# A change to a kernel

A Trainium2 kernel in Tile. Each change is traced through the code before it is run; then its result is given, and at the end why.

## The kernel

This version passes the check below.

~~~python
from contextlib import ExitStack
import concourse.bass as bass
import concourse.tile as tile
from concourse import mybir
from concourse.ap import dram_disjoint_views
from concourse.masks import make_identity
from concourse._compat import with_exitstack
F32 = mybir.dt.float32
U8 = mybir.dt.uint8
I32 = mybir.dt.int32
AF = mybir.ActivationFunctionType
OP = mybir.AluOpType
AX = mybir.AxisListType
P = 128
SLOPE = 0.2
EPS = 1e-5
TINY = 1e-37
HEADS = [8, 4, 1, 8]
SELF = [True, True, False, False]
ELU = [False, True, True, False]
BANK = 512
KMAX = 40
SEGS = 16
CAPS = [36, 25, 23, 22, 21, 21, 20, 20, 19, 19, 18, 18, 17, 17, 17, 16, 16, 15, 15, 15, 14, 14, 13, 13, 12, 11]
BOOST = 4096.0
FAR = -30000.0
ROW = 528
GROUP = 4
@with_exitstack
def tile_gat_dense(ctx: ExitStack, tc: tile.TileContext, x, adjT, ws, avs, out):
    nc = tc.nc
    N, F = adjT.shape[0], x.shape[1]
    NT = (N + P - 1) // P
    KC = F // P
    NL = len(HEADS)
    HF = F // 2
    def rows(t):
        return min(P, N - t * P)
    def width(blks):
        return len(blks) * P
    def split(n):
        cuts = [(NT * i + n - 1) // n for i in range(n + 1)]
        return [list(range(a, b)) for a, b in zip(cuts, cuts[1:])]
    EARLY = 11
    CHUNKS = [split(2), split(2), split(6), split(2)]
    WMAX = max(len(b) for c in CHUNKS for b in c) * P
    const = ctx.enter_context(tc.tile_pool(name="const", bufs=1))
    wpool = ctx.enter_context(tc.tile_pool(name="wpool", bufs=1))
    vpool = ctx.enter_context(tc.tile_pool(name="vpool", bufs=NT + EARLY))
    cpool = ctx.enter_context(tc.tile_pool(name="cpool", bufs=2))
    xpool = ctx.enter_context(tc.tile_pool(name="xpool", bufs=15))
    apool = ctx.enter_context(tc.tile_pool(name="apool", bufs=3))
    mpool = ctx.enter_context(tc.tile_pool(name="mpool", bufs=4))
    epool = ctx.enter_context(tc.tile_pool(name="epool", bufs=3))
    work = ctx.enter_context(tc.tile_pool(name="work", bufs=2))
    small = ctx.enter_context(tc.tile_pool(name="small", bufs=4))
    dram = ctx.enter_context(tc.tile_pool(name="dram", bufs=1, space=bass.MemoryType.DRAM))
    ps_o = ctx.enter_context(tc.tile_pool(name="ps_o", bufs=5, space=bass.MemoryType.PSUM))
    ps_t = ctx.enter_context(tc.tile_pool(name="ps_t", bufs=1, space=bass.MemoryType.PSUM))
    ps_v = ctx.enter_context(tc.tile_pool(name="ps_v", bufs=1, space=bass.MemoryType.PSUM))
    ident = const.tile([P, P], F32, name="ident")
    make_identity(nc, ident)
    minus_half = const.tile([P, 1], F32, name="minus_half")
    nc.gpsimd.memset(minus_half, -0.5)
    ones = const.tile([P, 1], F32, name="ones")
    nc.gpsimd.memset(ones, 1.0)
    loops_d = [dram.tile([rows(t), NT * P], U8, name=f"loops_{t}") for t in range(NT)]
    plain_d = [dram.tile([rows(t), NT * P], U8, name=f"plain_{t}") for t in range(NT)]
    x_d = [[x[t * P:t * P + rows(t), :] for t in range(NT)]]
    for l in range(1, NL):
        x_d.append([dram.tile([rows(t), F], F32, name=f"x_{l}_{t}") for t in range(NT)])
    x_d.append([out[t * P:t * P + rows(t), :] for t in range(NT)])
    def first_mask(t, blks):
        p, c0, wd = rows(t), blks[0] * P, width(blks)
        a = epool.tile([P, WMAX], I32, name="a", tag="e")
        real = min(N - c0, wd)
        nc.sync.dma_start(a[:p, :real], adjT[t * P:t * P + p, c0:c0 + real])
        m = mpool.tile([P, WMAX], U8, name="m")
        nc.vector.tensor_scalar(m[:p, :real], a[:p, :real], 0.0, None, OP.is_gt)
        if real < wd:
            nc.gpsimd.memset(m[:p, real:wd], 1)
        if t in blks:
            d0 = t * P - c0
            dg = work.tile([P, P], U8, name="dg")
            nc.vector.tensor_copy(dg[:p, :p], m[:p, d0:d0 + p])
            loop = work.tile([P, P], F32, name="loop")
            nc.vector.tensor_tensor(loop[:p, :p], a[:p, d0:d0 + p], ident[:p, :p], OP.add)
            nc.vector.tensor_scalar(m[:p, d0:d0 + p], loop[:p, :p], 0.0, None, OP.is_gt)
            nc.sync.dma_start(plain_d[t][:, t * P:t * P + p], dg[:p, :p])
            if d0:
                nc.sync.dma_start(plain_d[t][:, c0:t * P], m[:p, :d0])
            if d0 + p < wd:
                nc.sync.dma_start(plain_d[t][:, t * P + p:c0 + wd], m[:p, d0 + p:wd])
        else:
            nc.sync.dma_start(plain_d[t][:, c0:c0 + wd], m[:p, :wd])
        nc.sync.dma_start(loops_d[t][:, c0:c0 + wd], m[:p, :wd])
        return m
    def load_mask(l, t, blks):
        p, c0, wd = rows(t), blks[0] * P, width(blks)
        m = mpool.tile([P, WMAX], U8, name="m")
        nc.sync.dma_start(m[:p, :wd], (loops_d if SELF[l] else plain_d)[t][:, c0:c0 + wd])
        return m
    class Layer:
        def __init__(self, l):
            self.l, self.H, self.D = l, HEADS[l], F // HEADS[l]
            H, D = self.H, self.D
            self.DV = D + 1 if H > 1 else D
            self.w = wpool.tile([P, KC, 2, HF + 8], F32, name="w")
            for s in range(2):
                nc.scalar.dma_start(self.w[:, :, s, :HF],
                                    ws[l][:, s * HF:(s + 1) * HF].rearrange("(k p) n -> p k n", p=P))
            for s in range(2):
                av = work.tile([P, F], F32, name="av", tag="xn")
                nc.scalar.dma_start(av, bass.AP(tensor=avs[l].tensor, offset=avs[l].offset + s * F,
                                                ap=[[0, P], [1, F]]))
                for k in range(KC):
                    prod = work.tile([P, F], F32, name="prod", tag="y")
                    nc.vector.tensor_mul(prod.rearrange("p (s n) -> p s n", s=2),
                                         self.w[:, k, :, :HF],
                                         av.rearrange("p (s n) -> p s n", s=2))
                    nc.vector.tensor_reduce(self.w[:, k, s, HF:HF + H],
                                            prod.rearrange("p (h d) -> p h d", d=D), AX.X, OP.add)
            self.ab = cpool.tile([P, NT, 2, 8], F32, name="ab")
            nc.gpsimd.memset(self.ab, 0.0)
            self.c = cpool.tile([P, NT, 8], F32, name="c")
            self.hs = cpool.tile([P, NT, KC], F32, name="hs")
            self.aT = dram.tile([NT * H, P], F32, name=f"aT_{l}")
            self.vs = [None] * NT
        def project(self, t, xt):
            l, H, D, p = self.l, self.H, self.D, rows(t)
            st = small.tile([P, nc.vector.BN_STATS_DIM], F32, name="st")
            nc.vector.bn_stats(st[:p], xt[:p])
            mv = small.tile([P, nc.vector.BN_AGGR_DIM], F32, name="mv")
            nc.vector.bn_aggr(mv[:p], st[:p])
            ve = small.tile([P, 1], F32, name="ve")
            nc.gpsimd.tensor_scalar_add(ve[:p], mv[:p, 1:2], EPS)
            rstd = small.tile([P, 1], F32, name="rstd")
            nc.gpsimd.tensor_tensor(rstd[:p], ve[:p], minus_half[:p], OP.pow)
            xn = work.tile([P, F], F32, name="xn")
            nc.vector.tensor_scalar(xn[:p], xt[:p], mv[:p, 0:1], rstd[:p], OP.subtract, OP.mult)
            pt = ps_t.tile([P, KC, P], F32, name="pt")
            for k in range(KC):
                nc.tensor.transpose(pt[:, k, :p], xn[:p, k * P:(k + 1) * P], ident[:p, :p])
            hT = work.tile([P, KC, P], F32, name="hT")
            nc.scalar.activation(hT[:, :, :p], pt[:, :, :p], AF.Relu)
            if not SELF[l]:
                nc.vector.tensor_reduce(self.hs[:, t, :], hT[:, :, :p], AX.X, OP.add)
            pv = ps_v.tile([P, 2, BANK], F32, name="pv")
            for s in range(2):
                for k in range(KC):
                    nc.tensor.matmul(pv[:p, s, :HF + H], hT[:, k, :p], self.w[:, k, s, :HF + H],
                                     start=(k == 0), stop=(k == KC - 1))
            nc.scalar.activation(self.c[:p, t, :H], pv[:p, 1, HF:HF + H], AF.Exp, scale=SLOPE)
            nc.scalar.activation(self.ab[:p, t, :, :H], pv[:p, :, HF:HF + H], AF.Exp, scale=1.0 - SLOPE)
            v = vpool.tile([P, 9 * 65], F32, name="v")
            if H == 1:
                nc.vector.tensor_scalar(v[:p, :F].rearrange("p (s n) -> p s n", s=2), pv[:p, :, :HF],
                                        self.c[:p, t, 0:1], None, OP.mult)
            else:
                vh = v[:p, :H * (D + 1)].rearrange("p (h d) -> p h d", h=H)
                nc.vector.tensor_tensor(
                    vh[:, :, :D].rearrange("p (s h) d -> p s h d", s=2),
                    pv[:p, :, :HF].rearrange("p s (h d) -> p s h d", d=D),
                    self.c[:p, t, :H].rearrange("p (s h) -> p s h", s=2).unsqueeze(3)
                    .to_broadcast([p, 2, H // 2, D]), OP.mult)
                nc.gpsimd.tensor_copy(vh[:, :, D], self.c[:p, t, :H])
                if H == 8:
                    nc.gpsimd.memset(v[:, H * (D + 1):], 0.0)
            self.vs[t] = v
        def targets(self, tiles):
            H = self.H
            n = len(tiles) * H
            flat = work.tile([P, P], F32, name="flat")
            nc.gpsimd.tensor_copy(flat[:, :n].rearrange("p (t h) -> p t h", h=H),
                                  self.ab[:, tiles[0]:tiles[-1] + 1, 0, :H])
            pt = ps_t.tile([P, KC, P], F32, name="pt")
            nc.tensor.transpose(pt[:n, 0, :], flat[:, :n], ident)
            aTs = work.tile([P, P], F32, name="aTs")
            nc.vector.tensor_copy(aTs[:n], pt[:n, 0, :])
            nc.sync.dma_start(self.aT[tiles[0] * H:tiles[0] * H + n, :], aTs[:n])
        def target_row(self, h, blks):
            a = apool.tile([P, WMAX], F32, name="arow")
            src = bass.AP(tensor=self.aT.tensor, offset=self.aT.offset + (blks[0] * self.H + h) * P,
                          ap=[[0, P], [self.H * P, len(blks)], [1, P]])
            nc.sync.dma_start(a[:, :len(blks) * P].rearrange("p (t n) -> p t n", n=P), src)
            return a
        def mean(self):
            hm = small.tile([P, KC], F32, name="hm")
            nc.vector.tensor_reduce(hm, self.hs.rearrange("p t k -> p k t"), AX.X, OP.add)
            nc.vector.tensor_scalar(hm, hm, 1.0 / N, None, OP.mult)
            pv = ps_v.tile([P, 2, BANK], F32, name="pv")
            for s in range(2):
                for k in range(KC):
                    nc.tensor.matmul(pv[:, s, :HF], hm[:, k:k + 1].to_broadcast([P, P]),
                                     self.w[:, k, s, :HF], start=(k == 0), stop=(k == KC - 1))
            mean = cpool.tile([P, F], F32, name="mean", bufs=1)
            nc.vector.tensor_copy(mean.rearrange("p (s n) -> p s n", s=2), pv[:, :, :HF])
            return mean
    def twice(ap, gap):
        return bass.AP(tensor=ap.tensor, offset=ap.offset,
                       ap=[list(ap.ap[0]), [gap, 2], list(ap.ap[-1])])
    def elu(y, r, wd):
        neg = work.tile([P, F], F32, name="neg", bufs=1)
        nc.vector.tensor_scalar_min(neg[:r, :wd], y[:r, :wd], 0.0)
        th = work.tile([P, F], F32, name="th", bufs=1)
        nc.scalar.activation(th[:r, :wd], neg[:r, :wd], AF.Tanh, scale=0.5)
        nc.scalar.activation(neg[:r, :wd], neg[:r, :wd], AF.Exp)
        nc.vector.scalar_tensor_tensor(th[:r, :wd], neg[:r, :wd], 1.0, th[:r, :wd], OP.add, OP.mult)
        nc.vector.scalar_tensor_tensor(y[:r, :wd], y[:r, :wd], 0.0, th[:r, :wd], OP.max, OP.add)
    def attend(L, blks, heads, per_bank, xs, us, mean, first):
        l, H, D, DV = L.l, L.H, L.D, L.DV
        wd = width(blks)
        arows = [L.target_row(h, blks) for h in heads]
        every = [(h, b) for h in heads for b in blks]
        slots = [every[i:i + per_bank] for i in range(0, len(every), per_bank)]
        po = [ps_o.tile([P, BANK], F32, name="po") for _ in slots]
        where = {hb: (o, i * DV) for o, s in zip(po, slots) for i, hb in enumerate(s)}
        acc = None
        if H == 1:
            acc = work.tile([P, 5 * P], F32, name="acc", bufs=1)
            nc.gpsimd.memset(acc[:, :wd], 0.0)
        for t in range(NT):
            p = rows(t)
            m = first_mask(t, blks) if first else load_mask(l, t, blks)
            for h, arow in zip(heads, arows):
                e = epool.tile([P, WMAX], F32, name="e")
                nc.scalar.activation(e[:p, :wd], arow[:p, :wd], AF.Relu, bias=-1.0,
                                     scale=L.ab[:p, t, 1, h:h + 1])
                nc.vector.scalar_tensor_tensor(e[:p, :wd], e[:p, :wd], 1.0, m[:p, :wd], OP.add, OP.mult)
                if acc is not None:
                    nc.vector.scalar_tensor_tensor(acc[:p, :wd], e[:p, :wd], L.c[:p, t, h:h + 1],
                                                   acc[:p, :wd], OP.mult, OP.add)
                for b in blks:
                    o, o0 = where[h, b]
                    e0 = (b - blks[0]) * P
                    dst, mov = o[:, o0:o0 + DV], L.vs[t][:p, h * DV:(h + 1) * DV]
                    if H == 8:
                        dst = twice(dst, per_bank * DV - o0)
                        mov = twice(mov, (H - h) * DV)
                    nc.tensor.matmul(dst, e[:p, e0:e0 + P], mov,
                                     start=(t == 0 and o0 == 0), stop=(t == NT - 1),
                                     skip_group_check=True)
        den1 = None
        if acc is not None:
            den1 = ps_v.tile([P, 2, BANK], F32, name="pv")
            for i, b in enumerate(blks):
                nc.tensor.matmul(den1[:, 0, i:i + 1], acc[:, i * P:(i + 1) * P], ones, start=(i == 0),
                                 stop=True, skip_group_check=True)
        for o, slot in zip(po, slots):
            n = len(slot)
            if den1 is not None:
                i0 = slot[0][1] - blks[0]
                den = den1[:, 0, i0:i0 + n]
            else:
                den = o[:, :n * DV].rearrange("p (b d) -> p b d", d=DV)[:, :, D]
            rden = small.tile([P, 8], F32, name="rden")
            if SELF[l]:
                nc.vector.reciprocal(rden[:, :n], den)
            else:
                for i, (h, b) in enumerate(slot):
                    if h == 0:
                        nc.vector.tensor_scalar(us[b][:rows(b)], den[:rows(b), i:i + 1], 0.0, None, OP.is_equal)
                nc.vector.tensor_scalar_max(rden[:, :n], den, TINY)
                nc.vector.reciprocal(rden[:, :n], rden[:, :n])
            for i, (h, b) in enumerate(slot):
                r = rows(b)
                xc = xs[b][:r, h * D:(h + 1) * D]
                num = o[:r, i * DV:i * DV + D]
                if ELU[l]:
                    y = work.tile([P, F], F32, name="y")
                    nc.vector.tensor_scalar(y[:r, :D], num, rden[:r, i:i + 1], None, OP.mult)
                    if not SELF[l]:
                        nc.vector.scalar_tensor_tensor(y[:r, :D], mean[:r, h * D:(h + 1) * D], us[b][:r],
                                                       y[:r, :D], OP.mult, OP.add)
                    elu(y, r, D)
                    nc.vector.tensor_add(xc, xc, y[:r, :D])
                else:
                    nc.vector.scalar_tensor_tensor(xc, num, rden[:r, i:i + 1], xc, OP.mult, OP.add)
    def load_x(l, t):
        xt = xpool.tile([P, F], F32, name="xt")
        nc.sync.dma_start(xt[:rows(t)], x_d[l][t])
        return xt
    L = Layer(0)
    for tiles in CHUNKS[0]:
        for t in tiles:
            L.project(t, load_x(0, t))
        L.targets(tiles)
    for l in range(NL):
        H = L.H
        nxt = Layer(l + 1) if l + 1 < NL else None
        mean = None if SELF[l] else L.mean()
        group = 2 if H == 8 else 1
        per_bank = BANK // L.DV - (1 if H == 8 else 0)
        late = []
        for ci, blks in enumerate(CHUNKS[l]):
            xs = {b: load_x(l, b) for b in blks}
            us = {b: small.tile([P, 1], F32, name="u", bufs=NT) for b in blks} if not SELF[l] else {}
            for h0 in range(0, H, group):
                attend(L, blks, range(h0, h0 + group), per_bank, xs, us, mean, l == 0 and h0 == 0)
            for b in blks:
                r = rows(b)
                if not SELF[l] and not ELU[l]:
                    nc.vector.scalar_tensor_tensor(xs[b][:r], mean[:r], us[b][:r], xs[b][:r], OP.mult, OP.add)
                nc.scalar.dma_start(x_d[l + 1][b], xs[b][:r])
                if nxt is not None and (b < EARLY or b in CHUNKS[l][-1]):
                    nxt.project(b, xs[b])
            if nxt is not None and (blks[-1] < EARLY or blks is CHUNKS[l][-1]):
                nxt.targets(blks)
            elif nxt is not None:
                late.append(blks)
        for blks in late:
            for b in blks:
                if b >= EARLY:
                    nxt.project(b, load_x(l + 1, b))
            nxt.targets(blks)
        L = nxt
class Weights:
    def __init__(self, nc, pool, work, l, ws, avs):
        F = ws[l].shape[0]
        HF, KC = F // 2, F // P
        self.l, self.H, self.D = l, HEADS[l], F // HEADS[l]
        self.nc, self.work, self.HF = nc, work, HF
        self.w = pool.tile([P, KC, 2, HF + 8], F32, name="w")
        self.av = pool.tile([P, 2, F], F32, name="av", bufs=1)
        for s in range(2):
            nc.sync.dma_start(self.w[:, :, s, :HF],
                              ws[l][:, s * HF:(s + 1) * HF].rearrange("(k p) n -> p k n", p=P))
            nc.sync.dma_start(self.av[:, s, :], bass.AP(tensor=avs[l].tensor, offset=avs[l].offset + s * F,
                                                        ap=[[0, P], [1, F]]))
        if self.H < 8:
            nc.gpsimd.memset(self.w[:, :, :, HF + self.H:], 0.0)
        self.left = [(s, k) for s in range(2) for k in range(KC)]
    def fold(self):
        if not self.left:
            return
        nc, HF = self.nc, self.HF
        s, k = self.left.pop(0)
        prod = self.work.tile([P, 2 * HF], F32, name="prod", tag="y")
        nc.vector.tensor_mul(prod.rearrange("p (s n) -> p s n", s=2), self.w[:, k, :, :HF],
                             self.av[:, s, :].rearrange("p (s n) -> p s n", s=2))
        nc.vector.tensor_reduce(self.w[:, k, s, HF:HF + self.H],
                                prod.rearrange("p (h d) -> p h d", d=self.D), AX.X, OP.add)
def centred(nc, xt, small, work):
    st = small.tile([P, nc.vector.BN_STATS_DIM], F32, name="st")
    nc.vector.bn_stats(st, xt)
    mv = small.tile([P, nc.vector.BN_AGGR_DIM], F32, name="mv")
    nc.vector.bn_aggr(mv, st)
    xn = work.tile([P, xt.shape[1]], F32, name="xn")
    nc.vector.tensor_scalar(xn, xt, mv[:, 0:1], None, OP.subtract)
    ve = small.tile([P, 1], F32, name="ve")
    nc.vector.tensor_scalar_add(ve, mv[:, 1:2], EPS)
    return xn, ve
def rooted(nc, ve, small, half=None):
    rstd = small.tile([P, 1], F32, name="rstd")
    if half is not None:
        nc.gpsimd.tensor_tensor(rstd, ve, half, OP.pow)
        return rstd
    hv = small.tile([P, 1], F32, name="hv")
    nc.vector.tensor_scalar(hv, ve, -0.5, None, OP.mult)
    nc.vector.tensor_scalar(rstd.bitcast(I32), ve.bitcast(I32), -0.5, float(0x5F3759DF), OP.mult, OP.add)
    for _ in range(3):
        q = small.tile([P, 1], F32, name="q")
        nc.vector.tensor_scalar(q, rstd, rstd, hv, OP.mult, OP.mult)
        r2 = small.tile([P, 1], F32, name="rstd")
        nc.vector.tensor_scalar(r2, q, 1.5, rstd, OP.add, OP.mult)
        rstd = r2
    return rstd
def turned(nc, xn, ident, ps_t):
    KC = xn.shape[1] // P
    pt = ps_t.tile([P, KC, P], F32, name="pt")
    for k in range(KC):
        nc.tensor.transpose(pt[:, k, :], xn[:, k * P:(k + 1) * P], ident)
    return pt
def cut(nc, pt, work):
    hT = work.tile(list(pt.shape), F32, name="hT")
    nc.scalar.activation(hT, pt, AF.Relu)
    return hT
def projected(nc, W, hT, ps_v):
    KC = hT.shape[1]
    HF = KC * P // 2
    pv = ps_v.tile([P, 2, BANK], F32, name="pv")
    for s in range(2):
        for k in range(KC):
            nc.tensor.matmul(pv[:, s, :HF + 8], hT[:, k, :], W.w[:, k, s, :],
                             start=(k == 0), stop=(k == KC - 1))
    return pv
def scaled(nc, pv, rstd, work):
    v = work.tile([P, ROW], F32, name="v", bufs=3)
    nc.scalar.activation(v.rearrange("p (s n) -> p s n", s=2), pv[:, :, :ROW // 2], AF.Copy, scale=rstd)
    return v
@with_exitstack
def tile_gat_stack(ctx: ExitStack, tc: tile.TileContext, x, adj, adjT, ws, avs, out):
    nc = tc.nc
    NP, F = x.shape
    N = adjT.shape[0]
    NT = NP // P
    NL = len(HEADS)
    SEG = NP // SEGS
    BINS = KMAX + 1
    LIST = KMAX + 1
    const = ctx.enter_context(tc.tile_pool(name="const", bufs=1))
    dram = ctx.enter_context(tc.tile_pool(name="dram", bufs=1, space=bass.MemoryType.DRAM))
    lists_d = dram.tile([NP, LIST], I32, name="lists")
    lists_v = dram_disjoint_views(lists_d[:, :], NT)
    tabs = [dram.tile([NP + 1, ROW], F32, name=f"tab{i}") for i in range(2)]
    tabs_v = [dram_disjoint_views(t[:, :], NT) for t in tabs]
    ident = const.tile([P, P], F32, name="ident")
    make_identity(nc, ident)
    half = const.tile([P, 1], F32, name="half")
    nc.gpsimd.memset(half, -0.5)
    idx = const.tile([P, NT, LIST], I32, name="idx")
    bad = const.tile([1, 1], I32, name="bad")
    with ExitStack() as c1:
        once = c1.enter_context(tc.tile_pool(name="once", bufs=1))
        wpool = c1.enter_context(tc.tile_pool(name="w0", bufs=1))
        apool = c1.enter_context(tc.tile_pool(name="adj", bufs=2))
        big = c1.enter_context(tc.tile_pool(name="big", bufs=3))
        work = c1.enter_context(tc.tile_pool(name="work0", bufs=2))
        small = c1.enter_context(tc.tile_pool(name="small0", bufs=4))
        ps_t = c1.enter_context(tc.tile_pool(name="ps_t0", bufs=1, space=bass.MemoryType.PSUM))
        ps_v = c1.enter_context(tc.tile_pool(name="ps_v0", bufs=1, space=bass.MemoryType.PSUM))
        ps_n = c1.enter_context(tc.tile_pool(name="ps_n", bufs=4, space=bass.MemoryType.PSUM))
        pad = once.tile([1, ROW], F32, name="pad")
        nc.gpsimd.memset(pad, 0.0)
        nc.gpsimd.memset(pad[:, ROW - 8:], FAR)
        for t in tabs:
            nc.sync.dma_start(t[NP:NP + 1, :], pad)
        keys_i = apool.tile([P, NP], I32, name="a")
        nc.gpsimd.iota(keys_i, [[-1, NP]], base=NP, channel_multiplier=0)
        keys = once.tile([P, NP], F32, name="keys")
        nc.vector.tensor_copy(keys, keys_i)
        boost = once.tile([P, P], F32, name="boost")
        nc.vector.tensor_scalar(boost, ident, BOOST, None, OP.mult)
        top = once.tile([P, NT, KMAX], F32, name="top")
        total = once.tile([P, NT], F32, name="total")
        W = Weights(nc, wpool, work, 0, ws, avs)
        while W.left:
            W.fold()
        for t in range(NT):
            a = apool.tile([P, NP], I32, name="a")
            nc.sync.dma_start(a, adj[t * P:(t + 1) * P, :])
            key = apool.tile([P, NP], F32, name="key")
            nc.vector.scalar_tensor_tensor(key, a, 0.0, keys, OP.is_gt, OP.mult, accum_out=total[:, t:t + 1])
            dg = key[:, t * P:(t + 1) * P]
            nc.vector.tensor_add(dg, dg, boost)
            cand = small.tile([P, SEGS * 8], F32, name="cand")
            for g in range(SEGS):
                nc.vector.max(cand[:, g * 8:(g + 1) * 8], key[:, g * SEG:(g + 1) * SEG])
            for r in range(0, KMAX, 8):
                nc.vector.max(top[:, t, r:r + 8], cand)
                if r + 8 < KMAX:
                    nc.vector.match_replace(cand, top[:, t, r:r + 8], cand, -1.0)
            xt = work.tile([P, F], F32, name="xt")
            nc.scalar.dma_start(xt, x[t * P:(t + 1) * P, :])
            xn, ve = centred(nc, xt, small, work)
            pv = projected(nc, W, cut(nc, turned(nc, xn, ident, ps_t), work), ps_v)
            v = scaled(nc, pv, rooted(nc, ve, small, half), work)
            nc.sync.dma_start(tabs_v[0][t][t * P:(t + 1) * P, :], v)
        flat = top.rearrange("p t k -> p (t k)")
        nc.vector.tensor_scalar(flat, flat, 0.0, None, OP.max)
        deg = small.tile([P, NT], F32, name="deg", bufs=1)
        cap = big.tile([P, NT * BINS], F32, name="b")
        nc.vector.tensor_scalar(cap[:, :NT * KMAX], flat, 0.0, None, OP.is_gt)
        nc.vector.tensor_reduce(deg, cap[:, :NT * KMAX].rearrange("p (t k) -> p t k", k=KMAX), AX.X, OP.add)
        held = small.tile([P, NT], F32, name="held", bufs=1)
        nc.vector.tensor_reduce(held, top, AX.X, OP.add)
        nc.vector.tensor_scalar(top[:, :, 0], top[:, :, 0], -BOOST, None, OP.add)
        lists = once.tile([P, NT, LIST], I32, name="lists_s")
        nc.vector.tensor_scalar(lists[:, :, :KMAX], top, -1.0, float(NP), OP.mult, OP.add)
        nc.gpsimd.iota(lists[:, :, KMAX], [[P, NT]], base=0, channel_multiplier=1)
        wrong = small.tile([P, 3], F32, name="wrong", bufs=1)
        m1 = small.tile([P, NT], F32, name="m1", bufs=1)
        nc.vector.scalar_tensor_tensor(m1, held, -BOOST, total, OP.add, OP.not_equal)
        nc.vector.tensor_reduce(wrong[:, 0:1], m1, AX.X, OP.add)
        own = small.tile([P, NT], F32, name="own", bufs=1)
        nc.vector.tensor_copy(own, lists[:, :, KMAX])
        first = small.tile([P, NT], F32, name="first", bufs=1)
        nc.vector.tensor_copy(first, lists[:, :, 0])
        nc.vector.scalar_tensor_tensor(own, own, float(N) - 0.5, own, OP.is_gt, OP.add)
        nc.vector.tensor_tensor(m1, own, first, OP.not_equal)
        nc.vector.tensor_reduce(wrong[:, 1:2], m1, AX.X, OP.add)
        bins = small.tile([P, BINS], F32, name="bins", bufs=1)
        bins_i = small.tile([P, BINS], I32, name="bins_i", bufs=1)
        nc.gpsimd.iota(bins_i, [[-1, BINS]], base=KMAX, channel_multiplier=0)
        nc.vector.tensor_copy(bins, bins_i)
        BT = BINS * NT
        o = big.tile([P, BT], F32, name="b")
        nc.vector.tensor_tensor(o.rearrange("p (b t) -> p b t", t=NT),
                                deg.unsqueeze(1).to_broadcast([P, BINS, NT]),
                                bins.unsqueeze(2).to_broadcast([P, BINS, NT]), OP.is_equal)
        upper = once.tile([P, P], F32, name="upper")
        nc.gpsimd.memset(upper, 1.0)
        nc.gpsimd.affine_select(upper, upper, [[1, P]], OP.is_gt, 0.0, base=0, channel_multiplier=-1)
        ones = once.tile([P, P], F32, name="ones")
        nc.gpsimd.memset(ones, 1.0)
        before = once.tile([P, BT], F32, name="before")
        run = [once.tile([P, BT + 1], F32, name=f"run{i}") for i in range(2)]
        nc.vector.memset(run[0][:, 0:1], 0.0)
        for c0 in range(0, BT, BANK):
            c1_ = min(BT, c0 + BANK)
            pn = ps_n.tile([P, BANK], F32, name="pn")
            nc.tensor.matmul(pn[:, :c1_ - c0], upper, o[:, c0:c1_], start=True, stop=True)
            nc.vector.tensor_copy(before[:, c0:c1_], pn[:, :c1_ - c0])
            pn = ps_n.tile([P, BANK], F32, name="pn")
            nc.tensor.matmul(pn[:, :c1_ - c0], ones, o[:, c0:c1_], start=True, stop=True)
            nc.scalar.activation(run[0][:, 1 + c0:1 + c1_], pn[:, :c1_ - c0], AF.Copy)
        step, at = 1, 0
        while step < BT:
            src, dst = run[at], run[1 - at]
            nc.gpsimd.tensor_copy(dst[:, :step], src[:, :step])
            nc.vector.tensor_add(dst[:, step:BT], src[:, step:BT], src[:, :BT - step])
            step, at = 2 * step, 1 - at
        nc.vector.tensor_add(before, before, run[at][:, :BT])
        nc.vector.tensor_mul(before, before, o)
        rank = small.tile([P, NT], F32, name="rank", bufs=1)
        nc.vector.tensor_reduce(rank, before.rearrange("p (b t) -> p t b", t=NT), AX.X, OP.add)
        rank_i = once.tile([P, NT], I32, name="rank_i")
        nc.vector.tensor_copy(rank_i, rank)
        for t in range(NT):
            nc.gpsimd.indirect_dma_start(
                out=lists_v[t], out_offset=bass.IndirectOffsetOnAxis(ap=rank_i[:, t:t + 1], axis=0),
                in_=lists[:, t, :], in_offset=None)
        nc.sync.dma_start(idx, lists_d.rearrange("(t p) k -> p t k", p=P))
        limit = big.tile([P, NT * BINS], F32, name="b")
        limit = limit[:, :NT * KMAX].rearrange("p (t k) -> p t k", k=KMAX)
        nc.gpsimd.memset(limit, 0.0)
        for t in range(NT):
            nc.gpsimd.memset(limit[:, t, CAPS[t]:], 1.0)
        over = big.tile([P, NT * BINS], F32, name="b")
        over = over[:, :NT * KMAX].rearrange("p (t k) -> p t k", k=KMAX)
        nc.vector.scalar_tensor_tensor(over, idx[:, :, :KMAX], NP - 0.5, limit, OP.is_lt, OP.mult)
        nc.vector.tensor_reduce(wrong[:, 2:3], over, AX.XY, OP.add)
        pn = ps_n.tile([P, BANK], F32, name="pn")
        nc.tensor.matmul(pn[0:1, :3], ones[:, 0:1], wrong, start=True, stop=True)
        worst = small.tile([1, 1], F32, name="worst", bufs=1)
        nc.vector.tensor_reduce(worst, pn[0:1, :3], AX.X, OP.max)
        nc.vector.tensor_copy(bad, worst)
    with tc.If(nc.values_load(bad[0:1, 0:1]) > 0) as cond:
        tile_gat_dense(tc, x[:N, :], adjT, ws, avs, out)
    with cond.Else():
        tile_gat_lists(tc, x, ws, avs, out, ident, half, idx, tabs, tabs_v)
@with_exitstack
def tile_gat_lists(ctx: ExitStack, tc: tile.TileContext, x, ws, avs, out, ident, half, idx, tabs, tabs_v):
    nc = tc.nc
    NP, F = x.shape
    NT = NP // P
    NL = len(HEADS)
    LOOK = 9
    xpool = ctx.enter_context(tc.tile_pool(name="xpool", bufs=1))
    wpool = ctx.enter_context(tc.tile_pool(name="wpool", bufs=2))
    gpool = ctx.enter_context(tc.tile_pool(name="gpool", bufs=LOOK))
    spool = ctx.enter_context(tc.tile_pool(name="spool", bufs=3))
    work = ctx.enter_context(tc.tile_pool(name="work", bufs=2))
    small = ctx.enter_context(tc.tile_pool(name="small", bufs=4))
    dram = ctx.enter_context(tc.tile_pool(name="dram", bufs=1, space=bass.MemoryType.DRAM))
    ps_o = ctx.enter_context(tc.tile_pool(name="ps_o", bufs=3, space=bass.MemoryType.PSUM))
    ps_t = ctx.enter_context(tc.tile_pool(name="ps_t", bufs=2, space=bass.MemoryType.PSUM))
    ps_v = ctx.enter_context(tc.tile_pool(name="ps_v", bufs=1, space=bass.MemoryType.PSUM))
    xs = [xpool.tile([P, F], F32, name=f"x{t}") for t in range(NT)]
    own_d = [[dram.tile([P, ROW], F32, name=f"own{i}_{t}") for t in range(NT)] for i in range(2)]
    ids = [idx[:, t, KMAX:KMAX + 1] for t in range(NT)]
    def gather(out_, table, which):
        nc.gpsimd.indirect_dma_start(out=out_, out_offset=None, in_=table,
                                     in_offset=bass.IndirectOffsetOnAxis(ap=which, axis=0))
    waiting = []
    def scatter():
        while waiting:
            dst, t, rows = waiting.pop(0)
            nc.gpsimd.indirect_dma_start(out=dst, out_offset=bass.IndirectOffsetOnAxis(ap=ids[t], axis=0),
                                         in_=rows, in_offset=None)
    class Tile:
        def __init__(self, l, t, W):
            self.l, self.t, self.W = l, t, W
            self.k0 = list(range(0, CAPS[t], GROUP))
            self.groups = []
        def fetch(self):
            l, t = self.l, self.t
            k0 = self.k0[len(self.groups)]
            if l == 0 and k0 == 0:
                gather(xs[t], x, ids[t])
            g = gpool.tile([P, GROUP, ROW], F32, name="g")
            n = min(GROUP, CAPS[t] - k0)
            for q in range(n):
                if l > 0 and k0 + q == 0:
                    nc.sync.dma_start(g[:, 0, :], own_d[l % 2][t])
                else:
                    gather(g[:, q, :], tabs[l % 2], idx[:, t, k0 + q:k0 + q + 1])
            self.groups.append((k0, n, g))
        def scored(self, i):
            H = HEADS[self.l]
            k0, n, g = self.groups[i]
            if i == 0:
                self.s = small.tile([P, 8], F32, name="s")
                nc.vector.tensor_copy(self.s[:, :H], g[:, 0, F // 2:F // 2 + H])
                self.wt = spool.tile([P, KMAX, 8], F32, name="wt")
                self.po = ps_o.tile([P, BANK], F32, name="po")
            z = small.tile([P, GROUP, 8], F32, name="z")
            nc.vector.tensor_tensor(z[:, :n, :H], g[:, :n, ROW - 8:ROW - 8 + H],
                                    self.s[:, :H].unsqueeze(1).to_broadcast([P, n, H]), OP.add)
            nc.vector.scalar_tensor_tensor(z[:, :n, :H], z[:, :n, :H], SLOPE, z[:, :n, :H], OP.mult, OP.max)
            nc.scalar.activation(self.wt[:, k0:k0 + n, :H], z[:, :n, :H], AF.Exp)
        def group(self, i):
            H, K, wt = HEADS[self.l], CAPS[self.t], self.wt
            D = F // H
            k0, n, g = self.groups[i]
            for q in range(n):
                v = g[:, q, :].rearrange("p (s m) -> p s m", s=2)[:, :, :F // 2]
                if H == 1:
                    nc.scalar.activation(v, v, AF.Copy, scale=wt[:, k0 + q, 0:1])
                elif q == 3:
                    for h in range(H):
                        u = v[:, h * 2 // H, h * D % (F // 2):h * D % (F // 2) + D]
                        nc.scalar.activation(u, u, AF.Copy, scale=wt[:, k0 + q, h:h + 1])
                else:
                    v = v.rearrange("p s (h d) -> p s h d", d=D)
                    nc.vector.tensor_tensor(v, v, wt[:, k0 + q, :H].rearrange("p (s h) -> p s h", s=2)
                                            .unsqueeze(3).to_broadcast([P, 2, H // 2, D]), OP.mult)
            for q in range(n):
                nc.tensor.matmul(self.po, ident, g[:, q, :].rearrange("p (s m) -> p s m", s=2)[:, :, :F // 2],
                                 start=(k0 + q == 0), stop=(k0 + q == K - 1))
        def divisors(self):
            H, K = HEADS[self.l], CAPS[self.t]
            den = self.den = small.tile([P, 8], F32, name="den")
            nc.vector.tensor_reduce(den[:, :H], self.wt[:, :K, :H].rearrange("p k h -> p h k"), AX.X, OP.add)
            nc.vector.tensor_scalar_max(den[:, :H], den[:, :H], TINY)
            nc.vector.reciprocal(den[:, :H], den[:, :H])
        def means(self):
            H, po, den = HEADS[self.l], self.po, self.den
            D = F // H
            self.y = work.tile([P, F], F32, name="y")
            nc.vector.tensor_tensor(self.y.rearrange("p (h d) -> p h d", h=H),
                                    po.rearrange("p (h d) -> p h d", h=H),
                                    den[:, :H].unsqueeze(2).to_broadcast([P, H, D]), OP.mult)
        def bent(self):
            if ELU[self.l]:
                neg = work.tile([P, F], F32, name="neg", bufs=1)
                nc.scalar.activation(neg, self.y, AF.Relu, scale=-1.0)
                self.ex = work.tile([P, F], F32, name="ex", bufs=1)
                nc.scalar.activation(self.ex, neg, AF.Exp, scale=-1.0)
        def added(self):
            y, xt = self.y, xs[self.t]
            if ELU[self.l]:
                nc.vector.scalar_tensor_tensor(xt, self.ex, -1.0, xt, OP.add, OP.add)
                nc.vector.scalar_tensor_tensor(xt, y, 0.0, xt, OP.max, OP.add)
            else:
                nc.vector.tensor_add(xt, xt, y)
            if self.W is None:
                waiting.append((out_v[self.t], self.t, xt))
            else:
                self.xn, ve = centred(nc, xt, small, work)
                self.rstd = rooted(nc, ve, small)
        def turn(self):
            if self.W is not None:
                self.pt = turned(nc, self.xn, ident, ps_t)
        def cut(self):
            if self.W is not None:
                self.hT = cut(nc, self.pt, work)
        def project(self):
            if self.W is not None:
                self.pv = projected(nc, self.W, self.hT, ps_v)
        def rows(self):
            if self.W is not None:
                v = scaled(nc, self.pv, self.rstd, work)
                nc.sync.dma_start(own_d[(self.l + 1) % 2][self.t], v)
                waiting.append((tabs_v[(self.l + 1) % 2][self.t], self.t, v))
    out_v = dram_disjoint_views(out, NT)
    ctx.enter_context(tc.manual_schedule(engines={mybir.EngineType.Pool, mybir.EngineType.PE,
                                                  mybir.EngineType.DVE, mybir.EngineType.Activation}))
    order = [t for a, b in zip(range(NT // 2), reversed(range(NT))) for t in (a, b)]
    W = None
    following = Weights(nc, wpool, work, 1, ws, avs)
    for l in range(NL):
        if l == 0:
            W, following, fold_at = following, None, range(8)
            folding = W
        else:
            W, following, fold_at = following, None, range(24, 24 + 4 * 8, 4)
        tiles = [Tile(l, t, W) for t in order]
        steps = [(tl, i) for tl in tiles for i in range(len(tl.k0))]
        at = {}
        fetched = 0
        for s in range(-1, len(steps) + 6):
            def do(place):
                for piece in at.pop((s, place), []):
                    piece()
            while fetched < min(len(steps), s + LOOK):
                steps[fetched][0].fetch()
                fetched += 1
            do("first")
            if s + 1 < len(steps):
                steps[s + 1][0].scored(steps[s + 1][1])
            do("scored")
            if 0 <= s < len(steps):
                tl, i = steps[s]
                tl.group(i)
                if i == len(tl.k0) - 1:
                    late = 1 if ELU[l] else 0
                    for d, place, piece in [(0, "last", tl.divisors), (1, "last", tl.means),
                                            (2, "scored", tl.bent), (1 + late, "last", tl.added),
                                            (2 + late, "first", tl.turn), (2 + late, "scored", tl.cut),
                                            (2 + late, "last", tl.project), (3 + late, "scored", tl.rows),
                                            (3 + late, "last", scatter)]:
                        at.setdefault((s + d, place), []).append(piece)
            do("last")
            if s == 16 and l + 2 <= NL - 1:
                following = folding = Weights(nc, wpool, work, l + 2, ws, avs)
            if s in fold_at:
                folding.fold()
        scatter()
        if l == 0:
            while folding.left:
                folding.fold()
def kernel(x, adj, L0_gnn_W, L0_gnn_a_src, L0_gnn_a_dst, L1_gnn_W, L1_gnn_a_l, L1_gnn_a_r, L2_gnn_W,
           L2_gnn_attn, L3_gnn_W, L3_gnn_a):
    import numpy as np
    import concourse.bacc as bacc
    from concourse.bass_utils import run_bass_kernel_spmd
    def pair(a, b):
        return np.ascontiguousarray(np.stack([np.asarray(a).reshape(-1), np.asarray(b).reshape(-1)]))
    W0, W3 = np.asarray(L0_gnn_W), np.asarray(L3_gnn_W)
    a2, a3 = np.asarray(L2_gnn_attn), np.asarray(L3_gnn_a)
    F, d3 = W0.shape[1], W3.shape[2]
    N = np.asarray(x).shape[0]
    pad = -N % P
    arrays = {
        "x": np.pad(np.asarray(x), ((0, pad), (0, 0))),
        "adj": np.pad(np.asarray(adj), ((0, pad), (0, pad))),
        "adjT": np.ascontiguousarray(np.asarray(adj).T),
        "w0": np.ascontiguousarray(W0.T),
        "w1": np.asarray(L1_gnn_W),
        "w2": np.asarray(L2_gnn_W),
        "w3": np.ascontiguousarray(W3.transpose(1, 0, 2)).reshape(F, -1),
        "a0": pair(L0_gnn_a_src, L0_gnn_a_dst),
        "a1": pair(L1_gnn_a_l, L1_gnn_a_r),
        "a2": pair(a2[:F], a2[F:]),
        "a3": pair(a3[:, :d3], a3[:, d3:]),
    }
    arrays = {f"in_{k}": np.ascontiguousarray(v) for k, v in arrays.items()}
    nc = bacc.Bacc("TRN2", target_bir_lowering=False, num_devices=1)
    aps = {k: nc.dram_tensor(k, v.shape, mybir.dt.from_np(v.dtype), kind="ExternalInput").ap()
           for k, v in arrays.items()}
    out = nc.dram_tensor("out", arrays["in_x"].shape, F32, kind="ExternalOutput").ap()
    with tile.TileContext(nc) as tc:
        tile_gat_stack(tc, aps["in_x"], aps["in_adj"], aps["in_adjT"], [aps[f"in_w{l}"] for l in range(4)],
                       [aps[f"in_a{l}"] for l in range(4)], out)
    r = run_bass_kernel_spmd(nc, [arrays], core_ids=[0])
    return r.results[0]["out"][:N]
~~~

## The check

Each version is built for the chip and then run in the instruction-level simulator with its race detector on. The run must end, and the outputs must be finite and agree with the reference within bounds. A version can fail by a data race, a semaphore race, a deadlock, NaN or inf, wrong values, a read of memory that it has not written, or a refusal by the build. The simulator fills memory that was never written with NaN and refuses most reads of bytes that still belong to an earlier tile. Tile gives a tile its slot at its first write; tiles of one tag take their slots in the order in which the code first writes them, while other ready work may be reordered; a deadlock over slots is found when the kernel is built. The race detector takes semaphore waits and drains, with what follows from them, as order. Queue order serves between TensorE's matmuls and transposes, except in the row-tile case below; on another engine it does not order a compute instruction's write after an earlier compute instruction's read, whatever the distance. It also counts as data races, when nothing orders them, two engines on one PSUM bank and 32-partition quadrant, reads included; two matmuls from different row tiles of one tiling mode into one bank and quadrant; and two Pool instructions in which different Q7 cores both read or both write the same 16 partitions, the cores being counted from each operand's start partition. A wait on an engine's compute instruction covers its earlier compute instructions. Most reads of SBUF or PSUM bytes last written under another tensor's name are refused, padding included.

## Change 1, to the kernel above

~~~diff
--- before.py
+++ after.py
@@ -666,15 +666,11 @@
     out_v = dram_disjoint_views(out, NT)
     ctx.enter_context(tc.manual_schedule(engines={mybir.EngineType.Pool, mybir.EngineType.PE,
                                                   mybir.EngineType.DVE, mybir.EngineType.Activation}))
-    order = [t for a, b in zip(range(NT // 2), reversed(range(NT))) for t in (a, b)]
+    order = list(reversed(range(NT)))
     W = None
     following = Weights(nc, wpool, work, 1, ws, avs)
     for l in range(NL):
-        if l == 0:
-            W, following, fold_at = following, None, range(8)
-            folding = W
-        else:
-            W, following, fold_at = following, None, range(24, 24 + 4 * 8, 4)
+        W, following = following, None
         tiles = [Tile(l, t, W) for t in order]
         steps = [(tl, i) for tl in tiles for i in range(len(tl.k0))]
         at = {}
@@ -702,14 +698,14 @@
                                             (3 + late, "last", scatter)]:
                         at.setdefault((s + d, place), []).append(piece)
             do("last")
-            if s == 16 and l + 2 <= NL - 1:
-                following = folding = Weights(nc, wpool, work, l + 2, ws, avs)
-            if s in fold_at:
-                folding.fold()
+            if s == 16 and l + 2 < NL:
+                following = Weights(nc, wpool, work, l + 2, ws, avs)
+            if l == 0 and s in (0, 1, 2):
+                for _ in range(3):
+                    W.fold()
+            if s >= 24 and s % 4 == 0 and following is not None:
+                following.fold()
         scatter()
-        if l == 0:
-            while folding.left:
-                folding.fold()
 def kernel(x, adj, L0_gnn_W, L0_gnn_a_src, L0_gnn_a_dst, L1_gnn_W, L1_gnn_a_l, L1_gnn_a_r, L2_gnn_W,
            L2_gnn_attn, L3_gnn_W, L3_gnn_a):
     import numpy as np
~~~

### Trace

**Step 1. The diff, in order.**
- Hunk 1a: `order` becomes 25, 24, …, 0 instead of 0, 25, 1, 24, …. This moves every step index and the timing of tags `g`, `wt`, `s`, `po`, `pt`, `pv`, `y`, `v`, `rstd`, and of `own_d` and `tabs`.
- Hunk 1b: `fold_at` and `folding` go; `W, following = following, None` remains.
- Hunk 2a: `Weights(l + 2)` is still made at `s == 16`, now under `l + 2 < NL` (tags `w`, `av`).
- Hunk 2b: in layer 0, `W.fold()` is called three times at each of s = 0, 1, 2 (`prod`, tag `y`; `W.w[:, k, s, HF:HF + H]`).
- Hunk 2c: `following.fold()` runs at s ≥ 24 with s % 4 == 0.
- Hunk 2d: the fold loop after layer 0 is removed.

**Step 2. Sizes.** The input shapes are not printed. `CAPS` has 26 entries and `ROW` = 528 = 2 × (256 + 8), which gives NT = 26, F = 512, KC = 4. `self.left` then holds 2 × 4 = 8 folds. Steps per tile are ceil(CAPS/4): 9 for tile 0, 7 for tile 1, 6 for tiles 2–5, 5 for tiles 6–14, 4 for tiles 15–23, 3 for tiles 24 and 25. The sum is 9 + 7 + 24 + 45 + 36 + 6 = 127, so s runs from −1 to 132.

**Step 3. Does the new order cover every tile?** `reversed(range(NT))` names 0 to 25 once each. `Tile` indexes `CAPS[t]`, `idx[:, t, …]`, `xs[t]` and `own_d[…][t]` by t, never by position. A layer gathers from `tabs[l % 2]` and scatters into `tabs_v[(l + 1) % 2]`, so no tile reads another tile's result of the same layer. The values do not depend on the order.

**Step 4. Are layer 0's folds done before the first projection?** `projected` reads `W.w[:, k, s, :]`, including columns 256 to 259 (H = 4), which only `fold` writes; columns 260 to 263 come from the `memset` in `Weights`. Tile 25 takes steps 0, 1, 2. `ELU[0]` is False, so `late` = 0 and `(2 + late, "last", tl.project)` lands at s = 4. Folds: three at s = 0, three at s = 1, two at s = 2, and the ninth call leaves at `if not self.left: return`. All eight precede s = 4 in the code, so Tile draws the read-after-write edges from DVE to PE.

**Step 5. Are the later weights folded in full?** In layer 0, `following` (weights 2) is made at s = 16 and folded at s = 24, 28, …, 52: eight calls, far below 132, and later calls return at once. Its first reader is layer 1's project at s = 2 + 3 = 5, after all of them. Layer 1 does the same for weights 3. In layer 2, `2 + 2 < 4` is False, `following` stays None and `following is not None` skips the fold. In layer 3, W is None and `l == 0` keeps `W.fold()` away. The removed loop folded weights 2 only; hunk 2c takes that over, and no hand-written wait went with it.

**Step 6. Can tag `av` (bufs=1) or `w` (bufs=2) block?** The `av` of weights 1 is last read at s = 2 and rewritten at s = 16. The `av` of weights 2 is last read at layer 0, s = 52, and rewritten at layer 1, s = 16. Weights 3 needs the `w` slot of weights 1, whose last read is layer 0's project at s = 128. Every release comes earlier in the code than the write that needs the slot.

**Step 7. Can tag `y` (bufs=2) deadlock under `manual_schedule`?** Let e be a tile's last step. `prod` is written by `tensor_mul` and read by the next DVE instruction, `tensor_reduce`. Three folds in a row therefore alternate slots, each freed by an earlier DVE instruction, with Tile's semaphores between write and read. In layer 0, `means` and `added` both sit at (e + 1, "last"), so `y` is fully read before that step's fold. In layer 1, `y` lives from e + 1 to e + 2. Tile ends are 2, 5, 9, 13, …, 41, 46, 51, 56. Folds at 24, 28, …, 44 miss e + 1 = 26, 30, …, 42; the fold at s = 52 meets e + 1 = 52. There `y` holds one slot and `prod` takes the other, whose previous holder was the `prod` of s = 48 or the `y` finished at s = 48. At most two are live.

**Step 8. The short tiles back to back.** The smallest gap between ends is 3 (e = 2, then 5).
- `pv` (bufs=1): written at e + 2 + late "last", read by `rows` at e + 3 + late "scored"; the next write is at e + 5 + late.
- `pt`: `turn` and `cut` share one step.
- `po` (bufs=3): tile 25 writes from s = 0 and `means` reads at s = 3; tile 24 writes from s = 3; tile 23 from s = 6. Two are live, each 512 fp32 in its own bank, each group opened with `start=(k0 + q == 0)`.
- `wt` (bufs=3): first written one step before the tile's start, last read by `divisors` at e; two are live.
- `rstd` (bufs=4, four tiles per `rooted`): the last is read at e + 3 + late "scored", and the next `added` is at e + 4 + late.
- `neg` and `ex` (bufs=1): written and read within e + 2.
- `v` (bufs=3): stored and scattered within e + 3 + late.

None of these needs a slot that a later instruction frees.

**Step 9. Tag `g` (bufs=9).** At step s, `fetched < s + LOOK` brings in steps up to s + 8, and step s − 1's `group` is already written. At s = −1 that is steps 0–7; at s = 60, steps 60–68 are live; from s = 118 all are fetched. Nine slots suffice whatever the tile lengths.

**Step 10. Layer boundaries.** The last tile is now tile 0, e = 126; its latest piece is at 126 + 4 = 130, inside the range, so `at` empties. Layer l + 1's first fetch reads `own_d[…][25]`, stored at s = 5 or 6 of the layer before.
- Write after read: layer 1's first scatter into `tabs[0]` moves to s = 6. Its source `v` descends from DVE work issued after the DVE and ACT instructions that waited for layer 0's last gathers, so semaphore waits order it.
- Read after write: the last scatter through `tabs_v` is followed by gathers of the whole table. How Tile links `dram_disjoint_views` to the table is not printed. The diff alters neither access; it only makes the last writer tile 0 instead of tile 13.

**Step 11. Legality and space.** No pool, shape, dtype or engine changes. The moved folds are the same two DVE instructions on SBUF operands that start at partition 0. `tile_gat_dense` is untouched.

**Step 12. Weighing.** No fault was found in values, slots or order. The riskiest new access is tile 25's projection at s = 4 of layer 0, which reads the folded columns of `W.w`. It is closed by `if l == 0 and s in (0, 1, 2):` with `for _ in range(3)`, nine calls for eight folds. The remaining doubt lies in the unprinted view tracking and in how Tile orders the Sync queue. The version is expected to pass.

Verdict before the run: it passes the check (chance of passing: 90 in 100).

### Result

The version passed the check. It also gave the right result on a Trainium2 chip.

## Why change 1 passed

A near version read memory that it had not written, or went out of bounds:

~~~text
RuntimeError: Attempt to read data for sbuf tensor w_28649 (id: 4037) accessed memory that's potentially conflicting with
  - a_1692 (line 440, id: 301)
~~~

From that version to this one:

~~~diff
--- before.py
+++ after.py
@@ -671,9 +671,5 @@
     following = Weights(nc, wpool, work, 1, ws, avs)
     for l in range(NL):
-        if l == 0:
-            W, following, fold_at = following, None, range(8)
-            folding = W
-        else:
-            W, following, fold_at = following, None, range(24, 24 + 4 * 8, 4)
+        W, following = following, None
         tiles = [Tile(l, t, W) for t in order]
         steps = [(tl, i) for tl in tiles for i in range(len(tl.k0))]
@@ -703,12 +699,12 @@
                         at.setdefault((s + d, place), []).append(piece)
             do("last")
-            if s == 16 and l + 2 <= NL - 1:
-                following = folding = Weights(nc, wpool, work, l + 2, ws, avs)
-            if s in fold_at:
-                folding.fold()
+            if s == 16 and l + 2 < NL:
+                following = Weights(nc, wpool, work, l + 2, ws, avs)
+            if l == 0 and s in (0, 1, 2):
+                for _ in range(3):
+                    W.fold()
+            if s >= 24 and s % 4 == 0 and following is not None:
+                following.fold()
         scatter()
-        if l == 0:
-            while folding.left:
-                folding.fold()
 def kernel(x, adj, L0_gnn_W, L0_gnn_a_src, L0_gnn_a_dst, L1_gnn_W, L1_gnn_a_l, L1_gnn_a_r, L2_gnn_W,
            L2_gnn_attn, L3_gnn_W, L3_gnn_a):
~~~

`projected` reads `W.w[:, k, s, :]`. In weights 1 (H = 4), columns 256 to 259 are written only by `fold`, in 2 × 4 = 8 calls. With the reversed order, tile 25 (`CAPS` 11, three steps, ending at s = 2) projects at s = 4, inside `do("last")`. The rule comes from the code: all eight folds must be traced before that point. `if l == 0 and s in (0, 1, 2):` with `for _ in range(3)` makes nine calls by s = 2.

The near version kept the reversed order but folded once per step over `range(8)`. At s = 4, `do("last")` runs before the fold, so only four folds were done, all for half 0. The matmuls for half 1 read columns 256 to 259 before any write under `w`. The message fits: `w_28649` conflicts with `a_1692`, likely weights 1 on bytes last held by a tile `a` of the closed `adj` pool.

In the original kernel `range(8)` was protected by the order. Tile 0 came first with nine steps, so the first projection fell at s = 10. The near version on a chip: not run. This version gave the right result there.

The trace in hindsight. The forecast was right. Step 4 decided it: projection at s = 4, eight folds finished by s = 2. Step 12 named the same access and its closing line, and the near version's message confirms that risk. 

Step 2 inferred NT = 26 and F = 512 from `CAPS` and `ROW`, since the shapes are not printed. Step 10 rested on the unprinted tracking of `dram_disjoint_views`. The pass with the race detector on settles that doubt and the Sync-queue doubt for the check. The right result on the chip supports this for that run.

To carry over. When the tile order of a hand-scheduled loop changes, recompute the step of the first read of any buffer that is filled piecewise at fixed steps. Count the fills traced before that read, minding their place within the step.
